# A change to a kernel

A Trainium2 kernel in raw Bass. Each change is traced through the code before it is run; then its result is given, and at the end why.

## The inputs

From the reference program:

~~~python
kernel_name = 'mk_decoder_preln_d4_seqx_r4_be1b2a'
~~~

The reference program's inputs, by name, type and shape:

~~~text
x: float32 [4, 512, 256]
ctx_1024: float32 [4, 64, 256]
fside_BxS2_0: float32 [4, 64]
mask_BxS2_bf1: bool [4, 64]
mask_BxS2_bk0: bool [4, 64]
L0_attn_in_proj_w: float32 [128, 256]
L0_attn_log_decay: float32 [64]
L0_attn_frequency: float32 [64]
L0_attn_coupling: float32 [4, 16, 16]
L0_attn_out_proj_w: float32 [256, 128]
L0_attn_gate_w: float32 [256, 256]
L0_attn_gate_b: float32 [256]
L0_attn_n1_g: float32 [256]
L0_attn_n1_b: float32 [256]
L0_attn_n2_g: float32 [256]
L0_attn_n2_b: float32 [256]
L0_attn_mlp_w1: float32 [1024, 256]
L0_attn_mlp_b1: float32 [1024]
L0_attn_mlp_w2: float32 [256, 1024]
L0_attn_mlp_b2: float32 [256]
L0_xattn_wq: float32 [256, 256]
L0_xattn_bq: float32 [256]
L0_xattn_wk: float32 [256, 256]
L0_xattn_bk: float32 [256]
L0_xattn_wv: float32 [256, 256]
L0_xattn_bv: float32 [256]
L0_xattn_wo: float32 [256, 256]
L0_xattn_bo: float32 [256]
L0_ffn_ln1_g: float32 [256]
L0_ffn_ln1_b: float32 [256]
L0_ffn_w1: float32 [1024, 256]
L0_ffn_b1: float32 [1024]
L0_ffn_ln2_g: float32 [1024]
L0_ffn_ln2_b: float32 [1024]
L0_ffn_w2: float32 [256, 1024]
L0_ffn_b2: float32 [256]
L1_attn_Wq: float32 [256, 128]
L1_attn_bq: float32 [128]
L1_attn_Wk: float32 [256, 128]
L1_attn_bk: float32 [128]
L1_attn_Wv: float32 [256, 128]
L1_attn_bv: float32 [128]
L1_attn_Wg: float32 [256, 128]
L1_attn_bg: float32 [128]
L1_attn_Wo: float32 [128, 256]
L1_attn_bo: float32 [256]
L1_attn_gamma: float32 [256]
L1_attn_beta: float32 [256]
L1_xattn_ln_m_g: float32 [256]
L1_xattn_ln_m_b: float32 [256]
L1_xattn_ln_l_g: float32 [256]
L1_xattn_ln_l_b: float32 [256]
L1_xattn_Wq: float32 [256, 1024]
L1_xattn_Wkv: float32 [256, 2048]
L1_xattn_Wout: float32 [1024, 256]
L1_ffn_Wq: float32 [256, 512]
L1_ffn_bq: float32 [512]
L1_ffn_bn_gamma: float32 [64]
L1_ffn_bn_beta: float32 [64]
L1_ffn_sub_key0: float32 [32, 32]
L1_ffn_sub_key1: float32 [32, 32]
L1_ffn_expert_down: float32 [256, 256]
L1_ffn_expert_up: float32 [256, 256]
L2_attn_Wq: float32 [256, 256]
L2_attn_bq: float32 [256]
L2_attn_Wk: float32 [256, 256]
L2_attn_bk: float32 [256]
L2_attn_Wv: float32 [256, 256]
L2_attn_bv: float32 [256]
L2_attn_Wo: float32 [256, 256]
L2_attn_bo: float32 [256]
L2_attn_attn_scale: float32 [1]
L2_xattn_ln_x_g: float32 [256]
L2_xattn_ln_x_b: float32 [256]
L2_xattn_ln_l_g: float32 [256]
L2_xattn_ln_l_b: float32 [256]
L2_xattn_qn_g: float32 [64]
L2_xattn_kn_g: float32 [64]
L2_xattn_Wq: float32 [256, 1024]
L2_xattn_Wkv: float32 [256, 2048]
L2_xattn_Wout: float32 [1024, 256]
L2_xattn_bout: float32 [256]
L2_ffn_router_w: float32 [8, 256]
L2_ffn_w1: float32 [256, 3072]
L2_ffn_w2: float32 [3072, 256]
L3_attn_w_q: float32 [256, 256]
L3_attn_w_k: float32 [256, 256]
L3_attn_w_v: float32 [256, 256]
L3_attn_w_o: float32 [256, 256]
L3_attn_b_o: float32 [256]
L3_attn_rel_k: float32 [257, 16]
L3_attn_rel_v: float32 [257, 16]
L3_xattn_ln_x_w: float32 [256]
L3_xattn_ln_x_b: float32 [256]
L3_xattn_ln_l_w: float32 [256]
L3_xattn_ln_l_b: float32 [256]
L3_xattn_Wq: float32 [256, 512]
L3_xattn_Wkv: float32 [256, 1024]
L3_xattn_q_scale: float32 [64]
L3_xattn_k_scale: float32 [64]
L3_xattn_Wo: float32 [512, 256]
L3_xattn_ln_o_w: float32 [256]
L3_xattn_ln_o_b: float32 [256]
L3_ffn_Wg: float32 [8, 256]
L3_ffn_W1: float32 [8, 512, 256]
L3_ffn_b1: float32 [8, 512]
L3_ffn_W2: float32 [8, 512, 256]
L3_ffn_b2: float32 [8, 512]
L3_ffn_W3: float32 [8, 256, 512]
L3_ffn_b3: float32 [8, 256]
~~~

## The kernel

This version passes the check below. Parts that the changes do not touch are left out, as marked.

~~~python
from contextlib import ExitStack, contextmanager
import numpy as np
import concourse.bass as bass
from concourse import mybir
F32 = mybir.dt.float32
ALU = mybir.AluOpType
ACT = mybir.ActivationFunctionType
AX = mybir.AxisListType
P = 128
D = 256
KC = D // P
B = 4
# ... lines 13 to 38 left out
class Core:
# ... lines 40 to 44 left out
        sb = self.sb
# ... lines 46 to 51 left out
        self.ps = ctx.enter_context(nc.psum_tensor("psum_banks", [P, 8, 512], F32))
# ... lines 53 to 60 left out
    def load_x(self, sp, b):
        rows = slice(TT * b, TT * b + TT)
        sp.dma_start(self.x[:, rows, :], self.dram["x"][:, rows, :]).then_inc(self.x_loaded[b], 16)
    def fill(self, sp):
        for g in range(GROUPS):
            for n in range(0, SORTED, 8):
                some = min(8, SORTED - n)
# ... lines 68 to 74 stand in the diff
        self.first_row = self.slots_r[mine[0]][0]
        src = self.dram["rows"][:, self.first_row:self.slots_r[mine[-1]][1]]
        self.rows = self.sb("row_vectors", list(src.shape), ctx)
        self.w0["rows"] = Loaded(self.rows, src)
    def side_inputs(self):
        return [w for n, w in self.w0.items() if n != "rows" and not n.startswith("L0_ffn_")]
    def begin_stage(self, n, ctx):
        pre, tiles = STAGE_ROWS[n]
# ... lines 83 to 97 left out
    def weight(self, name, ctx):
        src = self.dram[name]
        return Loaded(self.sb("w_" + name, list(src.shape), ctx, src.dtype), src)
    const = weight
    def load(self, sp, what, late=False):
        for w in what:
            whole = tuple(slice(None) for _ in w.src.shape)
# ... lines 105 to 108 left out
    def sb(self, name, shape, ctx=None, dtype=F32):
        self.used[name] = n = self.used.get(name, 0) + 1
        name = name if n == 1 else f"{name}_{n}"
        return (ctx or self.ctx).enter_context(self.nc.sbuf_tensor(name, shape, dtype))
# ... lines 113 to 117 left out
class Norm:
# ... lines 119 to 121 left out
        self.k, self.twice, self.gain, self.offset, self.tiles, self.rows = k, twice, gain, offset, tiles, rows
# ... lines 123 to 161 left out
    def act(self, act, dst, banks, chunks=KC):
        k, n = self.k, self.rows * self.tiles
        for c in range(chunks):
            act.wait_ge(self.s_turned, c + 1)
            if self.gain is None:
                act.copy(dst[:, c, 0:n], k.ps[:, banks[c], 0:n]).then_inc(self.s_ready, 1)
# ... lines 168 to 172 left out
def batch_tiles(k, b, of=None):
    v = (k.x if of is None else of)[:, :, :].rearrange("p (b t) d -> p b t d", b=B)
    return lambda t: v[:, bass.ds(b, 1), t, :].rearrange("p o d -> p (o d)")
def norm_all(k, st, twice=True, gain=None, offset=None, rows=None, once=None, load=(), later=()):
    nc = k.nc
    xT = k.sb("batches_normed_T", [P, KC, B * T], st)
    with ExitStack() as ts, signals(nc, "stats", "aggregated", "pool_order", "rstd", "normed", "turned",
# ... lines 180 to 185 left out
        with nc.Block() as block:
# ... lines 187 to 239 left out
            def _(act):
                for g in range(B):
                    for c in range(KC):
                        act.wait_ge(turned, KC * g + c + 1)
                        dst, src = xT[:, c, g * T:(g + 1) * T], k.ps[:, KC * g + c, :]
                        if gain is None:
                            act.copy(dst, src).then_inc(ready, 1)
# ... lines 247 to 254 left out
def l0_ffn(k):
# ... lines 256 to 259 left out
    ps = k.ps
    with ExitStack() as st:
# ... lines 262 to 280 left out
        with signals(nc, "stats", "aggr", "shift", "rstd", "normed", "unit_made", "moved", "squared", "square_added", "gain_made", "columns_made",
# ... lines 282 to 373 left out
            def _(pool):
# ... lines 375 to 397 left out
                pool.tensor_copy(b2w[:, :, :], b2.unsqueeze(2).to_broadcast([P, HC, P])).then_inc(columns_made, 1)
# ... lines 399 to 471 left out
def l0_attn(k):
# ... lines 473 to 481 left out
    at = {u: i for i, u in enumerate(units)}
    ps = k.ps
    with ExitStack() as st:
# ... lines 485 to 513 left out
        with signals(nc, "angles_loaded", "in_loaded", "out_loaded", "mlp_loaded", "rows_loaded", "reduced", "magged",
# ... lines 515 to 646 left out
            def _(act):
# ... lines 648 to 677 left out
                for i in range(2):
                    act.wait_ge(out_coupled, i + 1)
                    act.copy(m[:, i, :], ps[:, 6 + i, 0:D]).then_inc(out_moved, 1)
# ... lines 681 to 729 left out
            def _(dve):
# ... lines 731 to 789 left out
                def bias_gate(s):
                    for i in range(2):
                        dve.wait_ge(gate_made, 2 * s + i + 1)
                        dve.tensor_tensor(gt[:, s % 2, 2 * i:2 * i + 2, :],
                                          ps[:, 2 + i, :].rearrange("p (t d) -> p t d", t=2),
                                          gbr.unsqueeze(1).to_broadcast([P, 2, D]), ALU.add).then_inc(gate_biased, 1)
# ... lines 796 to 885 left out
    def __init__(self, dst, pairs, rows, n, add=None, mult=None, row=None, stats=None):
        self.dst, self.pairs, self.rows, self.n, self.stats = dst, pairs, rows, n, stats
        self.add, self.mult, self.row = add, mult, row
def project(k, products, batch=None):
# ... lines 890 to 892 left out
    with signals(k.nc, "made", "act_moved", "dve_moved", "batch_picked", "stats_made") as (
# ... lines 894 to 906 left out
        def _(act):
            for i in on_act:
# ... lines 909 to 911 left out
                if p.mult is None:
                    act.copy(p.dst, out).then_inc(act_moved, 1)
# ... lines 914 to 945 left out
def attend(k, items, heads, ahead=()):
# ... lines 947 to 952 left out
    PB = LAG + 1
    stores = [h for h in range(len(heads)) if heads[h].store is not None]
    with ExitStack() as st, signals(nc, "scored", "maxed", "exped", "inverted", "shared", "turned", "copied",
# ... lines 956 to 959 left out
        prob = k.sb("probs", [P, PB, wmax], st)
        pT = k.sb("probs_T", [P, 2, cmax, T], st)
# ... lines 962 to 977 left out
        with nc.Block() as block:
            @block.tensor
            def _(pe):
                for i in range(N + 4 + LAG):
                    if i < N:
# ... lines 983 to 987 left out
                        last.then_inc(scored, 1)
# ... lines 989 to 998 left out
                    if LAG <= i < N + LAG:
                        j = i - LAG
                        pe.wait_ge(shared, j + 1)
                        if j >= 2:
                            pe.wait_ge(copied, j - 1)
# ... lines 1004 to 1011 left out
                    if i >= 4 + LAG:
                        h, part = (i - 4 - LAG) // 4, (i - 4 - LAG) % 4
                        if part == 0:
                            pe.wait_ge(copied, 4 * h + 4)
# ... lines 1016 to 1018 left out
                            if before:
                                pe.wait_ge(stored, before)
# ... lines 1021 to 1026 left out
            def _(dve):
                o = Order(dve, order)
                for i in range(N + LAG):
                    if i < N:
                        it = items[i]
                        dve.wait_ge(scored, i + 1)
# ... lines 1033 to 1038 left out
                    if i >= LAG:
# ... lines 1040 to 1046 left out
                        dve.tensor_copy(pT[:, h % 2, c0:c1, t * P:(t + 1) * P],
                                        k.ps[:, 4 + j % 2, c0 * P:c1 * P]
                                        .rearrange("p (c q) -> p c q", q=P)).then_inc(copied, 1)
# ... lines 1050 to 1057 left out
            def _(pool):
                for j in range(N):
                    pool.wait_ge(inverted, j + 1)
                    w = prob[:, j % PB, 0:sum(items[j].halves)]
                    pool.tensor_scalar(w, w, inv[:, j % 4:j % 4 + 1], 1.0, ALU.mult, ALU.mult).then_inc(shared, 1)
            @block.scalar
            def _(act):
                for i in range(1, N + 4 + LAG):
# ... lines 1066 to 1074 left out
                    for n in range(4 * i - 4, min(4 * i, len(ahead)), 2):
                        act.wait_ge(ahead_made, n + 1)
                        act.copy(ahead[n].dst, ahead_bank(n)).then_inc(ahead_moved_act, 1)
                    if wide and LAG <= i < N + LAG:
# ... lines 1079 to 1084 left out
                        act.copy(pT[0:n, h % 2, 4, t * P:(t + 1) * P],
                                 turned_place(j, 4)[0:n, :]).then_inc(copied_fifth, 1)
                    if i >= 7 + LAG and (i - 4 - LAG) % 4 == 3:
                        h = (i - 4 - LAG) // 4
                        if heads[h].store is not None:
                            rows, dst = heads[h].store
                            act.wait_ge(valued, h + 1)
                            act.copy(dst, k.ps[rows, 6, :]).then_inc(stored, 1)
def l0_xattn(k):
    nc = k.nc
    NK, H, N = 64, 8, B * TT * KC
    PER = TT * KC
    W = 34
    ps = k.ps
# ... lines 1099 to 1102 left out
    for b in range(1, B):
        n = PER * (b - 1)
        own[n + 1], own[n + 2], own[n + 3], own[n + 6] = ("turn", b, 0), ("turn", b, 1), ("query", b, 0), ("query", b, 1)
    order = [own[n] for n in sorted(own)]
    by_act = [u for u in order if u[0] != "out"]
# ... lines 1108 to 1114 stand in the diff
        mv = k.sb("token_mv", [P, NT, 2], st)
        rs = k.sb("token_rstd", [P, 2, NT], st)
        xr = k.sb("normed", [P, 2, TT, D], st)
# ... lines 1118 to 1124 stand in the diff
        pT = k.sb("probs_T", [P, 2, 4, P], st)
        mx = k.sb("max", [P, 4, H], st)
        inv = k.sb("inv_sum", [P, 4, H], st)
        o = k.sb("attended", [P, 2, 2, D], st)
        oT = k.sb("attended_T", [P, 2, KC, 2 * P], st)
# ... lines 1130 to 1133 left out
        with signals(nc, "stats", "aggr", "shift", "rstd",
                     "normed", "zeroed", "bias_scaled", "shifted", "logged", "first_made", "first_moved", "values_made", "values_set",
                     "keys_set", "unit_made", "unit_moved", "out_made", "scored", "weighted", "maxed", "below", "exped",
                     "turned", "copied", "valued", "inverted", "stored", "biased", "added") as (
                stats, aggr, shift, rstd, normed, zeroed, bias_scaled,
                shifted, logged, first_made, first_moved, values_made, values_set, keys_set, unit_made, unit_moved,
                out_made, scored, weighted, maxed, below, exped, turned, copied, valued, inverted, stored, biased, added), \
                nc.Block() as block:
            @block.tensor
            def _(pe):
# ... lines 1144 to 1148 left out
                def query(bank, b, c):
                    for i in range(KC):
                        last = pe.matmul(bank, wq[:, i, c * P:(c + 1) * P], xT[:, b % 2, i, :], start=i == 0,
                                         stop=i == KC - 1)
                    return last
                def unit(kind, b, c):
# ... lines 1155 to 1167 left out
                    elif kind == "turn_out":
                        pe.wait_ge(stored, PER * b + 4 * c + 4)
# ... lines 1170 to 1174 left out
                    else:
                        pe.wait_ge(unit_moved, moved(("turn_out", b, c)))
                        for t in range(2):
                            for i in range(KC):
                                last = pe.matmul(bank[:, t * D:(t + 1) * D], oT[:, c, i, t * P:(t + 1) * P], wo[:, i, :],
# ... lines 1180 to 1183 left out
                for c in range(KC):
                    for i in range(KC):
                        last = pe.matmul(ps[:, 2 + c, 0:B * NK], wk[:, i, c * P:(c + 1) * P], ctx2[:, i, :, 0, :],
                                         start=i == 0, stop=i == KC - 1)
                    last.then_inc(first_made, 1)
                pe.wait_ge(first_moved, 2)
                for c in range(KC):
                    query(ps[:, 4 + c, :], 0, c).then_inc(first_made, 1)
                for b in range(B):
                    for i in range(KC):
                        last = pe.matmul(ps[:, 6 + b // 2, b % 2 * D:(b % 2 + 1) * D],
                                         ctx2[:, i, b, :, :].rearrange("p s n -> p (s n)"), wv[:, i, :], start=i == 0,
                                         stop=i == KC - 1)
                    if b % 2:
                        last.then_inc(values_made, 1)
# ... lines 1199 to 1214 stand in the diff
                        if j >= 2:
                            pe.wait_ge(copied, j - 1)
                        for a in range(4):
                            last = pe.transpose(ps[:, 3 + j % 2, a * P:(a + 1) * P],
                                                prob[:, j % 4, 2 * a:2 * a + 2, :].rearrange("p h n -> p (h n)"),
                                                k.ident[:, :])
                        last.then_inc(turned, 1)
                    if 3 <= n < N + 3:
                        j = n - 3
                        pe.wait_ge(copied, j + 1)
                        if j >= 2:
                            pe.wait_ge(stored, j - 1)
                        else:
                            pe.wait_ge(values_set, 2 * B)
                        for a in range(4):
                            last = pe.matmul(ps[:, 5 + j % 2, W * a:W * a + W], pT[:, j % 2, a, :],
                                             vb[:, j // PER, 4 * (j % KC) + a, :], start=True, stop=True)
                        last.then_inc(valued, 1)
                    if n in own:
                        unit(*own[n])
            @block.scalar
            def _(act):
                def exp(n):
                    act.wait_ge(below, n + 1)
                    act.activation(prob[:, n % 4, :, :], prob[:, n % 4, :, :], ACT.Exp).then_inc(exped, 1)
                def copy(n):
                    act.wait_ge(turned, n + 1)
                    if n >= 2:
                        act.wait_ge(valued, n - 1)
                    act.copy(pT[:, n % 2, :, :], ps[:, 3 + n % 2, :].rearrange("p (c q) -> p c q", c=4)).then_inc(copied, 1)
                def move(kind, b, c):
                    bank = ps[:, 7, :]
                    act.wait_ge(unit_made, moved((kind, b, c)))
                    if kind == "turn":
                        act.copy(xT[:, b % 2, c, :], bank).then_inc(unit_moved, 1)
                    elif kind == "query":
                        act.activation(qT[:, b % 2, c, :], bank, ACT.Identity, bias=bqs[:, c:c + 1],
                                       scale=0.25).then_inc(unit_moved, 1)
                    else:
                        if b:
                            act.wait_ge(out_made, 2 * b + c - 1)
                        act.copy(oT[:, c, :, :], bank.rearrange("p (c n) -> p c n", c=KC)).then_inc(unit_moved, 1)
                act.wait_ge(shifted, 1)
                act.activation(logw[:, 0, :], logw[:, 0, :], ACT.Ln).then_inc(logged, 1)
                for c in range(KC):
                    act.wait_ge(first_made, c + 1)
                    act.copy(xT[:, 0, c, :], ps[:, c, :]).then_inc(first_moved, 1)
                for c in range(KC):
                    act.wait_ge(first_made, KC + c + 1)
                    act.activation(kT[:, c, :, :], ps[:, 2 + c, 0:B * NK].rearrange("p (b n) -> p b n", b=B),
                                   ACT.Identity, bias=bk[:, c:c + 1]).then_inc(first_moved, 1)
                act.wait_ge(bias_scaled, 1)
                for c in range(KC):
                    act.wait_ge(first_made, 2 * KC + c + 1)
                    act.activation(qT[:, 0, c, :], ps[:, 4 + c, :], ACT.Identity, bias=bqs[:, c:c + 1],
                                   scale=0.25).then_inc(first_moved, 1)
                for n in range(LAST_SLOT + 1):
                    if 1 <= n < N + 1:
                        exp(n - 1)
                    if 2 <= n < N + 2:
                        copy(n - 2)
                    if n in own and own[n][0] != "out":
                        move(*own[n])
            @block.gpsimd
            def _(pool):
                def batch_rstd(b):
                    n = slice(TT * b, TT * b + TT)
                    pool.wait_ge(aggr, TT * (b + 1))
# ... lines 1283 to 1292 stand in the diff
                    pool.tensor_tensor(rows, rows, bo.unsqueeze(1).to_broadcast([P, 2, D]), ALU.add).then_inc(biased, 1)
                pool.memset(vb[:, :, :, :], 0.0).then_inc(zeroed, 1)
                for half in range(2):
                    pool.wait_ge(zeroed, half + 1)
                    pool.memset(vb[NK * half:NK * (half + 1), :, :, 32 + half:33 + half], 1.0).then_inc(zeroed, 1)
# ... lines 1298 to 1312 stand in the diff
                        bias(b, i - 5)
            @block.vector
            def _(dve):
                def tile_stats(t):
                    dve.bn_stats(stat[:, t, :], k.x[:, t, :]).then_inc(stats, 1)
# ... lines 1318 to 1330 left out
                def values(b):
                    dve.wait_ge(values_made, b // 2 + 1)
                    for half in range(2):
                        r = slice(NK * half, NK * (half + 1))
                        dve.tensor_tensor(vb[r, b, :, 16 * half:16 * half + 16],
                                          ps[r, 6 + b // 2, b % 2 * D:(b % 2 + 1) * D].rearrange(
                                              "p (i s d) -> p i s d", s=2, d=16)[:, :, half, :],
                                          bv[r, :].rearrange("p (i s d) -> p i s d", s=2, d=16)[:, :, half, :],
                                          ALU.add).then_inc(values_set, 1)
                def store(n):
                    b, i = n // PER, n % PER
                    h, t, c = i // 4, i // KC % 2, i % KC
                    out = ps[:, 5 + n % 2, 0:4 * W].rearrange("p (a e) -> p a e", e=W)
                    dve.wait_ge(valued, n + 1)
                    dve.reciprocal(inv[:, n % 4, :].rearrange("p (a s) -> p a s", s=2), out[:, :, 32:34]).then_inc(
                        inverted, 1)
                    if b and i % 4 == 0:
                        dve.wait_ge(unit_made, moved(("turn_out", b - 1, h)))
                    dve.wait_ge(inverted, n + 1)
                    dve.tensor_tensor(o[:, h, t, c * P:(c + 1) * P].rearrange("p (a s d) -> p a s d", s=2, d=16),
                                      out[:, :, 0:32].rearrange("p a (s d) -> p a s d", s=2),
                                      inv[:, n % 4, :].rearrange("p (a s) -> p a s", s=2).unsqueeze(3).to_broadcast(
                                          [P, 4, 2, 16]), ALU.mult).then_inc(stored, 1)
# ... lines 1354 to 1362 left out
                dve.tensor_scalar(logw[:, 0, :], logw[:, 0, :], 1e-20, 2.0 ** 20, ALU.add, ALU.mult).then_inc(shifted, 1)
                for t in range(TT):
                    tile_scale(t)
                for t in range(TT, 2 * TT):
                    tile_stats(t)
                tiles_aggr(1)
                dve.wait_ge(logged, 1)
                dve.tensor_scalar(logw[:, 0, :], logw[:, 0, :], -20 * float(np.log(2.0)), None, ALU.add).then_inc(
# ... lines 1371 to 1378 stand in the diff
                for b in range(B):
                    values(b)
                dve.wait_ge(shifted, 2)
                for n in range(LAST_SLOT + 1):
                    b, i = n // PER, n % PER
                    if n < N:
                        dve.wait_ge(scored, n + 1)
                        if n >= 4:
                            dve.wait_ge(turned, n - 3)
                        dve.tensor_tensor(prob[:, n % 4, :, :], ps[:, n % 3, :].rearrange("p (h n) -> p h n", h=H),
                                          logw[:, 0, b * NK:(b + 1) * NK].unsqueeze(1).to_broadcast([P, H, NK]),
                                          ALU.add).then_inc(weighted, 1)
                        dve.wait_ge(weighted, n + 1)
                        if n >= 4:
                            dve.wait_ge(below, n - 3)
                        dve.reduce_max(mx[:, n % 4, :], prob[:, n % 4, :, :], AX.X).then_inc(maxed, 1)
                    if 3 <= n < N + 3:
                        store(n - 3)
                    if b + 2 < B:
# ... lines 1398 to 1408 left out
def l2_attn(k):
    nc = k.nc
    GR, HG, W = 4, 4, 512
# ... lines 1412 to 1414 left out
    with ExitStack() as st:
        wq, wk, wv, wo = (k.weight(n, st) for n in ("L2_padded_Wq", "L2_padded_Wk", "L2_attn_Wv", "L2_padded_Wo"))
# ... lines 1417 to 1425 left out
        qT = k.sb("queries_T", [P, 2, GR, T], st)
        kT = k.sb("keys_T", [P, 2, GR, T], st)
        qm = k.sb("queries_below_max_T", [P, GR, T], st)
        top = k.sb("neg_max", [P, TT, W], st)
        va = k.sb("values_and_ones", [P, 2, TT, W], st)
        pT = k.sb("probs_T", [P, 4, 2, T], st)
# ... lines 1432 to 1434 left out
        ps = k.ps
# ... lines 1436 to 1459 left out
        with signals(nc, "loaded", "ones_set", "stats", "aggr", "shift", "rstd", "normed", "x_turned", "x_moved",
# ... lines 1461 to 1474 left out
            def _(pe):
# ... lines 1476 to 1528 left out
                def score(n):
# ... lines 1530 to 1539 left out
                    last.then_inc(scored, 1)
# ... lines 1541 to 1599 left out
            def _(act):
                def unit(kind, b, i, bank):
                    if kind == "turn":
                        act.wait_ge(x_turned, KC * b + i + 1)
                        act.copy(xT[:, i, :], ps[:, bank, :]).then_inc(x_moved, 1)
# ... lines 1605 to 1619 left out
                for n in range(SLOTS):
# ... lines 1621 to 1623 left out
                    if attend_at(n) and attend_at(n)[1] == 0:
# ... lines 1625 to 1628 left out
                        act.copy(ou[:, q % 2, :], ps[:, 6, :]).then_inc(sums_copied, 1)
# ... lines 1630 to 1679 left out
            def _(dve):
# ... lines 1681 to 1741 left out
                for n in range(SLOTS):
                    b, s = n // PER, n % PER
                    first, second = units_at(n)
                    if n < ITEMS:
                        g, t = s // TT, s % TT
                        dve.wait_ge(scored, n + 1)
# ... lines 1748 to 1781 left out
def latent_attention(k, pre, H, names, unit=None, mask=None, bias_row=None, gain_row=None, offset_row=None):
    nc = k.nc
    NC = 64
    W = H * 64
    A = W // 512
    HALF = (T + NC) // 2
    PAIRS = W // P
    NS = TT * PAIRS
    LAG = 2
    PB = 3
# ... lines 1792 to 1797 left out
    with ExitStack() as st:
        wq, wkv, wo = (k.weight(pre + n, st) for n in ("Wq", "Wkv", w_out))
        kmask = k.weight(mask, st) if mask else None
        ctx2 = k.sb("context_T_twice", [P, KC, B, 2, NC], st)
# ... lines 1802 to 1804 left out
        qT = k.sb("queries_T", [P, 2, PAIRS, T], st)
        kT = k.sb("keys_T", [P, PAIRS, NC + T + NC], st)
        v = k.sb("values", [P, TT, W], st)
        vc = k.sb("context_values", [P, PAIRS, NC], st)
        prob = k.sb("probs", [P, PB, 2 * (T + NC)], st)
        probc = k.sb("context_probs", [P, 2, TT, P], st)
        pT = k.sb("probs_T", [P, 2, 2, TT, T], st)
# ... lines 1812 to 1821 left out
        km = k.sb("key_mask", [P, B * NC], st) if mask else None
# ... lines 1823 to 1858 left out
        with signals(nc, "ctx_stat", "ctx_aggr", "ctx_shift", "ctx_rstd", "ctx_normed", "ctx_turned", "ctx_ready",
# ... lines 1860 to 1876 left out
            def _(sp):
# ... lines 1878 to 1882 left out
                sp.dma_start(wq[:, :, :], wq.src[:, :, :]).then_inc(q_loaded, 16)
                sp.dma_start(wo[:, :, :], wo.src[:, :, :]).then_inc(o_loaded, 16)
            @block.tensor
            def _(pe):
# ... lines 1887 to 1929 left out
                def out_part(b, n, bank):
                    t, part = n // PER_OUT, n % PER_OUT
                    if n == 0:
                        pe.wait_ge(stored, PAIRS * (b + 1))
# ... lines 1934 to 1975 left out
                def turn_probs(b, s):
                    q, t = b * PAIRS + s // 4, s % 4
                    for h in range(2):
# ... lines 1979 to 1982 left out
                        elif n >= 2:
                            pe.wait_ge(copied, 8 * q + 2 * t + h - (2 if n % 9 >= 2 else 1) + 1)
# ... lines 1985 to 1989 left out
                def turn_context_probs(b, s):
# ... lines 1991 to 1995 left out
                    pe.wait_ge(copied, 8 * q + 7)
# ... lines 1997 to 2000 left out
                def attended(b, j, part):
                    q = b * PAIRS + j
                    if part == 0:
                        pe.wait_ge(copied, 8 * q + 8)
                        pe.wait_ge(ctx_copied, q + 1)
                        if q >= 1:
                            pe.wait_ge(stored, q)
# ... lines 2008 to 2036 left out
                for b in range(B):
                    for s in range(NS):
# ... lines 2039 to 2055 left out
                        last.then_inc(scored, 1)
# ... lines 2057 to 2095 left out
            def _(act):
# ... lines 2097 to 2100 left out
                def project(i):
# ... lines 2102 to 2107 left out
                    else:
                        b, j = (i - N0) // NQ, (i - N0) % NQ // 2
                        act.mul(qT[:, b % 2, j, :], k.ps[:, i % 4, :], 0.125).then_inc(act_moved, 1)
# ... lines 2111 to 2126 left out
                def copy_ctx(b, j):
# ... lines 2128 to 2131 left out
                    act.copy(pTc[:, q % 2, :], k.ps[:, 4 + (9 * q + 8) % 2, :]).then_inc(ctx_copied, 1)
                def store(b, j):
                    q = b * PAIRS + j
                    act.wait_ge(valued, q + 1)
                    act.copy(qT[:, b % 2, j, :], k.ps[:, 6, :]).then_inc(stored, 1)
                def value(b, n):
                    t, a = n % (TT + 1), n // (TT + 1)
                    act.wait_ge(value_made, b * NV + n + 1)
                    if t < TT:
                        act.copy(v[:, t, a * 512:(a + 1) * 512], k.ps[:, 7, :]).then_inc(value_moved, 1)
# ... lines 2142 to 2262 left out
            def _(dve):
# ... lines 2264 to 2277 left out
                def project(i):
# ... lines 2279 to 2284 left out
                    else:
                        dve.tensor_copy(kT[:, (i - N0) % NQ // 2, NC:NC + T], k.ps[:, i % 4, :]).then_inc(dve_moved, 1)
# ... lines 2287 to 2306 left out
                def place(b):
# ... lines 2308 to 2312 left out
                    if b:
                        dve.wait_ge(scored, b * NS)
                    dve.tensor_copy(kT[0:64, :, NC + T:NC + T + NC], kc[0:64, :, b, :]).then_inc(placed, 1)
                    dve.tensor_copy(kT[64:128, :, 0:NC], kc[64:128, :, b, :]).then_inc(placed, 1)
# ... lines 2317 to 2319 left out
                def copy_probs(b, s):
# ... lines 2321 to 2323 left out
                    for h in range(2):
                        n = 9 * q + 2 * t + h
                        dve.wait_ge(prob_turned, n + 1)
                        dve.tensor_copy(pT[:, q % 2, h, :, t * P:(t + 1) * P], k.ps[:, 4 + n % 2, :].rearrange(
                            "p (c q) -> p c q", q=P)).then_inc(copied, 1)
# ... lines 2329 to 2371 left out
                if mask:
                    dve.tensor_scalar(km[:, :], kmask[:, 0, :], 1.0, -1.0, ALU.min, ALU.add).then_inc(mask_made, 1)
                    dve.wait_ge(mask_made, 1)
                    dve.tensor_scalar(km[:, :], km[:, :], 1e30, None, ALU.mult).then_inc(mask_made, 1)
# ... lines 2376 to 2379 left out
                for b in range(B):
                    for s in range(NS):
# ... lines 2382 to 2384 left out
                        dve.wait_ge(scored, g + 1)
# ... lines 2386 to 2442 left out
    ps = k.ps
# ... lines 2444 to 2835 left out
def l1_ffn(k):
    nc = k.nc
    NG, KEYS, QC, HEADS, LOW = 16, 32, 4, 8, 8
    ps = k.ps
    with ExitStack() as st:
        wq, down, up = (k.weight(n, st) for n in ("L1_ffn_Wq", "L1_ffn_expert_down", "L1_ffn_expert_up"))
        keys = k.weight("L1_sub_keys", st)
# ... lines 2843 to 2866 left out
        both = k.sb("pair_inverse", [P, 2, HEADS], st)
# ... lines 2868 to 2874 left out
        with signals(nc, "loaded", "stats", "aggr", "shift", "rstd", "normed", "x_turned", "x_moved", "q_projected",
# ... lines 2876 to 2895 left out
            def _(pe):
# ... lines 2897 to 2944 left out
                def sum_pairs(t):
                    if t >= 2:
                        pe.wait_ge(weighted, t - 1)
# ... lines 2948 to 2958 left out
                def outputs(t):
                    pe.wait_ge(weighted, t + 1)
# ... lines 2961 to 3004 left out
            def _(act):
                def move_x(b):
                    for c in range(KC):
                        act.wait_ge(x_turned, KC * b + c + 1)
                        act.copy(xT[:, c, b * T:(b + 1) * T], ps[:, c, :]).then_inc(x_moved, 1)
# ... lines 3010 to 3027 left out
                def copy_scores(t):
                    act.wait_ge(scored, t + 1)
# ... lines 3030 to 3033 left out
                    act.copy(s[:, t % 2, :, 0:KEYS], ps[:, t % 2, :].rearrange("p (g n) -> p g n", g=NG)).then_inc(
                        copied, 1)
                def exps(t):
                    act.wait_ge(copied, t + 1)
# ... lines 3038 to 3123 left out
            def _(dve):
# ... lines 3125 to 3143 left out
                def best_four(t):
                    dve.wait_ge(copied, t + 1)
# ... lines 3146 to 3185 left out
                def weigh(t):
# ... lines 3187 to 3190 left out
                    dve.tensor_tensor(wt[:, t % 2, :, :], ps[:, 2 + t % 2, 0:D].rearrange("p (c n) -> p c n", c=KC),
                                      gel[:, :, t * P:(t + 1) * P], ALU.mult).then_inc(weighted, 1)
# ... lines 3193 to 3200 left out
                dve.tensor_tensor(k2[:, :], keys[:, 0, :], keys[:, 0, :], ALU.mult).then_inc(keys_squared, 1)
# ... lines 3202 to 3212 left out
                dve.tensor_tensor(keys[:, 0, :], keys[:, 0, :], ps[:, 7, 0:P], ALU.mult).then_inc(keys_unit, 1)
# ... lines 3214 to 3252 left out
def l3_attn(k):
    nc = k.nc
    S, RING, BANKS = B, 8, 3
# ... lines 3256 to 3259 left out
    at = {u: i for i, u in enumerate(units)}
    ps = k.ps
    with ExitStack() as st:
        wq, wk, wv, wo = (k.weight("L3_attn_" + n, st) for n in ("w_q", "w_k", "w_v", "w_o"))
# ... lines 3264 to 3272 left out
        qT, kT, vT = (k.sb(n, [P, S, KC, T], st) for n in ("queries_T", "keys_T", "values_T"))
# ... lines 3274 to 3277 left out
        tot = k.sb("sums", [P, S, 2, 16], st)
# ... lines 3279 to 3284 left out
        with signals(nc, "loaded", "stats", "aggr", "shift", "rstd", "normed", "unit_made", "unit_moved",
# ... lines 3286 to 3298 left out
            def _(pe):
# ... lines 3300 to 3316 left out
                def scores(n):
# ... lines 3318 to 3322 left out
                    last.then_inc(scored, 1)
# ... lines 3324 to 3333 left out
                def spread_two(sp, t):
                    first = 8 * sp + 2 * t
                    pe.wait_ge(shares_moved, t + 1)
                    for n in (first, first + 1):
                        if n >= BANKS:
                            pe.wait_ge(weighted, n - BANKS + 1)
# ... lines 3340 to 3393 left out
            def _(act):
                dst = {"turn": xT, "query": qT, "key": kT, "value": vT}
                def move(u):
                    kind, s, c = units[u]
                    act.wait_ge(unit_made, u + 1)
                    act.copy(dst[kind][:, s, c, :], ps[:, 4 + u % 4, :]).then_inc(unit_moved, 1)
                for u in range(len(units)):
                    move(u)
                act.wait_ge(scored, len(pairs))
                for t in range(S):
                    act.copy(sc[:, t, :], ps[:, t, :]).then_inc(scores_moved, 1)
# ... lines 3405 to 3407 left out
                for t in range(S):
                    act.wait_ge(shares_turned, t + 1)
                    act.copy(e[:, t, :], ps[:, t, :]).then_inc(shares_moved, 1)
            @block.gpsimd
            def _(pool):
# ... lines 3413 to 3420 left out
                for s in range(S):
                    pool.wait_ge(normed, TT * (s + 1))
                    for h in range(2):
                        rows = k.x[:, TT * s + 2 * h:TT * s + 2 * h + 2, :]
                        pool.tensor_tensor(rows, rows, bo.unsqueeze(1).to_broadcast([P, 2, D]), ALU.add).then_inc(
                            biased, 1)
                for z in range(8):
                    sp, tp, i = z // 4, z // 2 % 2, z % 2
                    n = 8 * sp + 4 * tp + i
                    pool.wait_ge(weighted, n + 3)
# ... lines 3431 to 3433 left out
            def _(dve):
# ... lines 3435 to 3448 left out
                def multiply(n):
                    s, t = pairs[n]
                    dve.wait_ge(unit_moved, at["key", max(s, t), KC - 1] + 1)
                    if n >= 3:
                        dve.wait_ge(scored, n - 2)
# ... lines 3454 to 3456 left out
                def weigh(n):
# ... lines 3458 to 3462 left out
                    dve.scalar_tensor_tensor(out=av[:, n % RING, :, :], in0=vT[:, t, :, :],
                                             scalar=rv[:, s - t + S - 1:s - t + S],
                                             in1=ps[:, 2 * (n % BANKS):2 * (n % BANKS) + 2, :], op0=ALU.add,
                                             op1=ALU.mult).then_inc(weighted, 1)
# ... lines 3467 to 3519 left out
def sparse_experts(k, router_name, from_sigmoid, up_name, down_name, turn, bias=None):
# ... lines 3521 to 3530 left out
    with ExitStack() as st:
# ... lines 3532 to 3534 left out
        before = k.const("before_token", st)
# ... lines 3536 to 3543 left out
        row = k.sb("gate_row", [P, NT, 14], st)
# ... lines 3545 to 3568 left out
        ps = k.ps
# ... lines 3570 to 3572 left out
        with signals(nc, "stats", "aggr", "shift", "rstd", "normed", "turned", "ready", "scored", "rowed", "picked",
# ... lines 3574 to 3587 left out
            def _(sp):
# ... lines 3589 to 3596 left out
                def load_sorted(c):
# ... lines 3598 to 3601 left out
                    if c == 0:
                        sp.wait_ge(scored, GROUPS)
# ... lines 3604 to 3607 left out
                def store_rows(n):
                    sp.wait_ge(rows_made, n + 1)
                    i = n % SORTED * P
                    sp.dma_start(k.sorted_y[n // SORTED][i:i + P, :], y[:, n % RY, :]).then_inc(stored[n % RY], 16)
# ... lines 3612 to 3622 left out
            def _(pool):
# ... lines 3624 to 3638 left out
                for g in range(GROUPS):
                    for i in range(RY):
                        pool.wait_ge(stored[i], 16 * len(range(i, (g + 1) * SORTED, RY)))
# ... lines 3642 to 3652 left out
            def _(pe):
# ... lines 3654 to 3664 left out
                def route(g):
# ... lines 3666 to 3672 left out
                    last.then_inc(scored, 1)
# ... lines 3674 to 3743 left out
            def _(act):
                for g in range(GROUPS):
                    for half in range(GT // 4):
                        for c in range(KC):
                            bank = KC * half + c
                            act.wait_ge(turned, KC * GT // 4 * g + bank + 1)
                            if g:
                                act.wait_ge(scored, g)
                            act.copy(xT[:, c, 4 * half * P:4 * (half + 1) * P], ps[:, bank, :]).then_inc(ready, 1)
                    t = slice(GT * g, GT * g + GT)
                    if from_sigmoid:
                        act.wait_ge(scored, g + 1)
# ... lines 3756 to 3765 left out
                def move_hidden(n):
# ... lines 3767 to 3769 left out
                    act.copy(hT[:, n % 2, :], ps[:, 4 + n % 2, :]).then_inc(h_moved, 1)
# ... lines 3771 to 3786 left out
            def _(dve):
                o = Order(dve, order)
                BIGP = float(1 << 20)
                def pick(g):
# ... lines 3791 to 3793 left out
                    else:
                        dve.wait_ge(scored, g + 1)
# ... lines 3796 to 3905 left out
                def make_rows(n):
                    dve.wait_ge(down, n + 1)
                    if n >= RY:
                        dve.wait_ge(stored[n % RY], 16 * (n // RY))
# ... lines 3910 to 3976 left out
def program(nc, dram, slots_v, slots_r):
    with ExitStack() as ctx:
# ... lines 3979 to 4017 left out
        with signals(nc, "out_stored") as (stored,), nc.Block() as block:
            @block.sync
            def _(sp):
                sp.dma_start(dram["out"], k.x[:, :, :]).then_inc(stored, 16)
                sp.wait_ge(stored, 16)
def words_of_bools(m):
    return np.broadcast_to(np.repeat(m.view(np.uint8).reshape(1, -1), 4, axis=1).view(np.int32), (P, m.size))
def lay_out(a, arrays):
    f = np.float32
    w = a["L0_attn_in_proj_w"].T
    a["L0_in"] = np.concatenate([w, w[:, 64:], w[:, :64]], axis=1)
    a["L0_freq"] = np.concatenate([a["L0_attn_frequency"]] * 2)
    a["L0_decay"] = np.concatenate([a["L0_attn_log_decay"]] * 2)
    a["re_im_sign"] = np.repeat(np.array([1, -1], f), 64)
# ... lines 4032 to 4040 left out
    ctx = a["ctx_1024"]
    arrays["ctx_T_twice"] = np.ascontiguousarray(
        np.repeat(ctx.reshape(B, 1, 64, KC, P), 2, axis=1).transpose(4, 3, 0, 1, 2))
    arrays["ctx_rows"] = np.ascontiguousarray(ctx.transpose(1, 0, 2))
# ... lines 4045 to 4051 stand in the diff
        a["L2_padded_" + n] = w.reshape(D, 512)
    w = np.zeros((16, 32, D), f)
    w[:, 0:16] = a["L2_attn_Wo"].T.reshape(16, 16, D)
    a["L2_padded_Wo"] = w.reshape(512, D)
    for n, one in (("bq", 0), ("bk", 1)):
# ... lines 4057 to 4060 left out
    arrays["spread_sums"] = np.kron(np.eye(4, dtype=f), (np.arange(32) == 16).astype(f)[:, None] * np.ones((1, 32), f))
    q, c = np.arange(P)[:, None], np.arange(P)[None, :]
    hidden = (q // 64 > c // 64) | ((q // 64 == c // 64) & (c > q))
    arrays["block_mask"] = np.where(hidden, f(-1e30), f(0))
# ... lines 4065 to 4070 left out
    arrays["level_masks"] = np.stack([(j // (2 * h) == u // h) & (j // h % 2 == 0) for h in (1, 2, 4, 8, 16, 32, 64)],
                                     axis=1).astype(f)
    arrays["pair_mean"] = np.tile(np.eye(64, dtype=f) * f(0.5), (2, 2))
    arrays["group_of_32"] = np.repeat(np.eye(4, dtype=f), 32, axis=0)
# ... lines 4075 to 4080 left out
    for n in ("rel_k", "rel_v"):
        arrays[n + "_columns"] = np.ascontiguousarray(np.tile(a["L3_attn_" + n][128 - 3:128 + 4], (1, 8)).T)
    spread = np.repeat(np.eye(16, 32, dtype=f), 16, axis=0).reshape(KC, P, 32)
    arrays["head_rows"] = np.ascontiguousarray(spread.transpose(1, 0, 2))
    arrays["head_spread"] = np.tile(spread.transpose(2, 0, 1), (4, 1, 1))
    arrays["counting"] = np.ascontiguousarray(np.broadcast_to(np.arange(T, dtype=f)[None], (P, T)))
    arrays["before_token"] = (np.arange(P)[:, None] < np.arange(P)[None, :]).astype(f)
    earlier = np.arange(E)[None, :] < np.arange(E)[:, None]
    arrays["before_expert"] = np.ascontiguousarray(np.broadcast_to(earlier.reshape(1, -1), (P, E * E))).astype(f)
    arrays["tile_starts"] = (P * np.arange(SORTED, dtype=f))[None]
# ... lines 4091 to 4104 left out
def kernel(**inputs):
# ... lines 4106 to 4109 left out
    arrays = {"x": np.ascontiguousarray(a["x"].reshape(NT, P, D).transpose(1, 0, 2))}
    lay_out(a, arrays)
    slots_v, slots_r, at = {}, {}, 0
# ... lines 4113 to 4116 left out
    at = 0
# ... lines 4118 to 4125 left out
        arrays[n] = np.ascontiguousarray(w.reshape(w.shape[0] // P, P, w.shape[1]).transpose(1, 0, 2))
# ... lines 4127 to 4133 left out
~~~

## The check

Each version is built for the chip and then run in the instruction-level simulator with its race detector on. The run must end, and the outputs must be finite and agree with the reference within bounds. A version can fail by a data race, a semaphore race, a deadlock, NaN or inf, wrong values, a read of memory that it has not written, or a refusal by the build. The simulator fills memory that was never written with NaN and refuses most reads of bytes that still belong to an earlier tile.

## Change 1, to the kernel above

~~~diff
--- before.py
+++ after.py
@@ -68,7 +68,7 @@
                 sp.dma_start(self.sorted_x[g][n * P:(n + some) * P, :].rearrange("(n p) d -> p n d", p=P),
                              self.zeros[:, :].unsqueeze(1).to_broadcast([P, some, D])).then_inc(self.filled, 16)
     def begin_layer0(self, ctx):
-        names = ["L0_xattn_" + n for n in ("wq", "wk", "wv", "wo")] + ["ctx_T_twice", "head_mask8", "L0_side", "L0_ffn_w1",
+        names = ["L0_xattn_" + n for n in ("wq", "wk", "wv", "wo")] + ["ctx_T_twice", "head_mask2", "L0_side", "L0_ffn_w1",
                                                                        "L0_ffn_w2"]
         self.w0 = {n: self.weight(n, ctx) for n in names}
         mine = [r for r in ROWS if r.startswith("L0_")]
@@ -1108,7 +1108,7 @@
     LAST_SLOT = max(own)
     with ExitStack() as st:
         wq, wk, wv, wo = (k.w0["L0_xattn_" + n] for n in ("wq", "wk", "wv", "wo"))
-        ctx2, mask8, logw = k.w0["ctx_T_twice"], k.w0["head_mask8"], k.w0["L0_side"]
+        ctx2, mask2, logw = k.w0["ctx_T_twice"], k.w0["head_mask2"], k.w0["L0_side"]
         bq, bk = k.vec("L0_xattn_bq"), k.vec("L0_xattn_bk")
         bv, bo = k.row("L0_xattn_bv"), k.row("L0_xattn_bo")
         stat = k.sb("token_stat", [P, NT, 6], st)
@@ -1118,7 +1118,7 @@
         xT = k.sb("normed_T", [P, 2, KC, T], st)
         qT = k.sb("queries_T", [P, 2, KC, T], st)
         kT = k.sb("keys_T", [P, KC, B, NK], st)
-        km = k.sb("keys_by_head", [P, B, 2 * H, NK], st)
+        km = k.sb("keys_by_two_heads", [P, B, KC, 2, NK], st)
         vb = k.sb("values_in_twos", [P, B, H, W], st)
         bqs = k.sb("query_bias_scaled", [P, KC], st)
         prob = k.sb("probs", [P, 4, H, NK], st)
@@ -1199,16 +1199,18 @@
                 for n in range(LAST_SLOT + 1):
                     b, t, c = n // PER, n % PER // KC, n % KC
                     if n < N:
-                        pe.wait_ge(keys_set, 2 * b + c + 1)
+                        pe.wait_ge(keys_set, KC)
                         if b == 0:
                             pe.wait_ge(first_moved, 6)
                         else:
                             pe.wait_ge(unit_moved, moved(("query", b, KC - 1)))
                         if n >= 3:
                             pe.wait_ge(weighted, n - 2)
-                        pe.matmul(ps[:, n % 3, :], qT[:, b % 2, c, t * P:(t + 1) * P],
-                                  km[:, b, H * c:H * c + H, :].rearrange("p h n -> p (h n)"), start=True,
-                                  stop=True).then_inc(scored, 1)
+                        for g in range(4):
+                            r = slice(32 * g, 32 * g + 32)
+                            last = pe.matmul(ps[:, n % 3, P * g:P * g + P], qT[r, b % 2, c, t * P:(t + 1) * P],
+                                             km[r, b, c, :, :].rearrange("p s n -> p (s n)"), start=True, stop=True)
+                        last.then_inc(scored, 1)
                     if 2 <= n < N + 2:
                         j = n - 2
                         pe.wait_ge(exped, j + 1)
@@ -1283,10 +1285,6 @@
                     pool.tensor_scalar(rs[:, 0, n], mv[:, n, 1], EPS, 1.0, ALU.add, ALU.mult).then_inc(shift, 1)
                     pool.wait_ge(shift, b + 1)
                     pool.tensor_tensor(rs[:, 1, n], rs[:, 0, n], k.half[:, 0:TT], ALU.pow).then_inc(rstd, 1)
-                def keys(b, c):
-                    pool.wait_ge(first_moved, 4)
-                    pool.tensor_tensor(km[:, b, H * c:H * c + H, :], kT[:, c, b, :].unsqueeze(1).to_broadcast([P, H, NK]),
-                                       mask8[:, :].unsqueeze(2).to_broadcast([P, H, NK]), ALU.mult).then_inc(keys_set, 1)
                 def bias(b, h):
                     pool.wait_ge(normed, TT * (b + 1))
                     rows = half_rows(b, h)
@@ -1298,15 +1296,12 @@
                 pool.wait_ge(zeroed, 3)
                 batch_rstd(0)
                 batch_rstd(1)
-                pool.wait_ge(keys_set, 2)
                 for n in range(N):
                     b, i = n // PER, n % PER
                     pool.wait_ge(maxed, n + 1)
                     pool.tensor_tensor(prob[:, n % 4, :, :], prob[:, n % 4, :, :],
                                        mx[:, n % 4, :].unsqueeze(2).to_broadcast([P, H, NK]),
                                        ALU.subtract).then_inc(below, 1)
-                    if i in (1, 2) and b + 1 < B:
-                        keys(b + 1, i - 1)
                     if i == 4 and b + 2 < B:
                         batch_rstd(b + 2)
                     if i in (5, 6):
@@ -1371,8 +1366,9 @@
                     shifted, 1)
                 dve.wait_ge(first_moved, 4)
                 for c in range(KC):
-                    dve.tensor_tensor(km[:, 0, H * c:H * c + H, :], kT[:, c, 0, :].unsqueeze(1).to_broadcast([P, H, NK]),
-                                      mask8[:, :].unsqueeze(2).to_broadcast([P, H, NK]), ALU.mult).then_inc(keys_set, 1)
+                    dve.tensor_tensor(km[:, :, c, :, :], kT[:, c, :, :].unsqueeze(2).to_broadcast([P, B, 2, NK]),
+                                      mask2[:, :].unsqueeze(1).unsqueeze(3).to_broadcast([P, B, 2, NK]),
+                                      ALU.mult).then_inc(keys_set, 1)
                 for t in range(TT, 2 * TT):
                     tile_scale(t)
                 dve.wait_ge(zeroed, 3)
@@ -4045,7 +4041,7 @@
     a["L0_side"] = np.broadcast_to(a["fside_BxS2_0"].reshape(1, -1), (P, B * 64))
     a["mask_bf1"] = words_of_bools(a["mask_BxS2_bf1"])
     a["mask_bk0"] = words_of_bools(a["mask_BxS2_bk0"])
-    arrays["head_mask8"] = np.repeat(np.eye(8, dtype=f), 16, axis=0)
+    arrays["head_mask2"] = np.tile(np.repeat(np.eye(2, dtype=f), 16, axis=0), (4, 1))
     for n in ("Wq", "Wk"):
         w = np.zeros((D, 16, 32), f)
         w[:, :, 0:16] = a["L2_attn_" + n].T.reshape(D, 16, 16)
~~~

### Trace

1. Hunks in order.
 (a) `begin_layer0`: the weight name `head_mask8` becomes `head_mask2`.
 (b) `l0_xattn`: the Python name `mask2` replaces `mask8`.
 (c) Buffer `km` goes from `[P, B, 2 * H, NK]` to `[P, B, KC, 2, NK]`.
 (d) PE: the wait on `keys_set` becomes `KC`, and one 512-column matmul with 128 rows becomes four 128-column matmuls on 32-row slices. All four write bank `n % 3`, with one `scored` increment on the last.
 (e) Pool: `keys(b, c)` is removed.
 (f) Pool: `pool.wait_ge(keys_set, 2)` and the `keys` call in the loop are removed.
 (g) DVE: the product for batch 0 becomes a product for all batches, once per chunk.
 (h) `lay_out`: the array `head_mask2` replaces `head_mask8`.

2. (a), (b), (h): who writes the mask? `np.repeat(np.eye(2), 16, axis=0)` is [32, 2], and the tile by `(4, 1)` makes it [128, 2]. `weight` sizes the buffer from `src.shape`, so it is [128, 2], and `mask2[:, :]` indexes two dims. `side_inputs` takes every `w0` entry that is neither `rows` nor `L0_ffn_`, so the new name joins the same list as the old one. The wait that follows that load is in a left-out line. The load group and its consumer engine (DVE) are those of the old mask's first use, and the mask is now read only there. Value: row p has a 1 in column `(p % 32) // 16`.

3. (c): space. Old `km` is 4·16·64·4 = 16384 bytes per partition, new is 4·2·2·64·4 = 4096 bytes. The sum shrinks, so nothing more is needed.

4. (g): shapes. `km[:, :, c, :, :]` is [P, 4, 2, 64] with steps 256, 64, 1. `kT[:, c, :, :]` is [P, 4, 64], and `unsqueeze(2)` plus broadcast gives [P, 4, 2, 64] with steps 64, 0, 1. `mask2[:, :].unsqueeze(1).unsqueeze(3)` is [P, 1, 2, 1], broadcast to steps 0, 1, 0. Each operand has three free dims. The Trainium skill's page on DVE scalar operands names the tensor_tensor layout as three 3-D patterns, and the partition count is carried apart, so the operands fit. All are in SBUF and start at partition 0, so no quadrants differ.

5. (g): is `kT` complete? ACT increments `first_moved` twice for `xT`, then twice for `kT`, then twice for `qT`. `dve.wait_ge(first_moved, 4)` therefore stands behind both `kT` activations, and each writes all B·NK = 256 columns. So batches 1 to 3 of `kT` exist as well as batch 0. That wait is untouched, directly above the changed loop.

6. (d): `keys_set` counts. DVE gives one per chunk, in total 2 = `KC`. Trip n = 0 waits for 2, n = 9 (b = 1, t = 0, c = 1) waits for 2, and n = 31 waits for 2. Two increments from one engine bring every batch and chunk of `km`, and nothing rewrites `km` afterwards. The value 2 cannot be met by anything else, because `keys` on Pool is gone. No printed line waits for more than 2 after the change.

7. (e), (f): did the removed Pool wait protect something else? After it Pool runs `pool.wait_ge(maxed, n + 1)` before touching `prob`, and `maxed` follows `scored` and `weighted`. `bias` waits for `normed`, and `batch_rstd` waits for `aggr`. The removed Pool writes went only to `km`. Could a circular wait arise? DVE's product needs `first_moved` 4, ACT's `kT` copy needs `first_made` 4, and PE issues that before the score loop. No cycle there.

8. (d): values. For g, rows 32g to 32g+31 of chunk c hold heads 2g and 2g+1. Column `P * g + 64 * s + n` is head 2g+s, key n, which matches the `"p (h n) -> p h n"` reading of the bank by DVE. With s = 0 the mask leaves rows 32g to 32g+15, with s = 1 the next sixteen. For g = 3 the columns are 384 to 511, inside the bank of 512. The sums are equal to the earlier 128-row product, whose other rows were multiplied by zero.

9. (d): legality. Stationary `qT[r, ...]` is 32 × 128 and moving `km[r, b, c, :, :]` is 32 × 128, both starting at partition 0, 32, 64 or 96. The TensorE page allows these row starts. The output starts at partition 0 and spans 128 partitions. Four `start=True` matmuls in one bank each clear the has_written bits, but each group is one matmul, so no partial sum is lost.

10. (d): do the four matmuls order themselves? At n = 0 they write `ps[:, 0, 0:128]`, `[128:256]`, `[256:384]` and `[384:512]`, all in bank 0, all four quadrants, from row tiles 0, 32, 64 and 96. The only increment is `last.then_inc(scored, 1)`, and no wait stands between them. The TensorE page says that matmuls on different row groups run concurrently in the array, starting about 4 ns apart. A 128-column stream takes about 53 ns warm, so their writes overlap in time. Starting and finishing in program order does not stop them from being in flight together.

11. What does that overlap mean in one bank? The Trainium skill's PSUM page states that different row tiles cannot access one bank at the same time and that software must synchronise them. Two such writes into one bank × quadrant raise `PSUM_COLLISION` from four fp32 columns on, even at different addresses. Disjoint columns therefore give no safety, and here each tile writes 128 columns. The old code had one 128-row matmul per bank, which could not meet this.

12. Does another line close it? `pe.wait_ge(weighted, n - 2)` orders the reuse of a bank three trips later, for example n = 3 against n = 0, and stands before the four-matmul loop, not inside it. The bank choice `n % 3` does not depend on g. At n = 16 all four go to bank 1, and at n = 31 again to bank 1. The pattern holds on every trip.

13. Neighbours: the transposes to banks 3 and 4, the value matmuls to 5 and 6, and the units in 7 use other banks. The early use of banks 0 to 2 by `xT` and `kT` is behind `first_moved` 6. The only collision is among the four new matmuls.

14. Weighing. Mask, shapes, counts, removed waits and arithmetic all hold. The fault that remains is four row tiles writing one PSUM bank with nothing between them, met at the first score n = 0 and on every later one. The forecast is a PSUM bank conflict reported as a race. The doubt is whether the simulator models concurrent row tiles or treats the PE queue as ordered; in the latter case the values would be right and the version would pass.

Verdict before the run: it fails with a data race (chance of passing: 30 in 100).

### Result

The version failed with a data race.

~~~text
PsumBankConflict: PSUM bank conflict (core 0): PE WRITE(psum_banks) and the earlier PE WRITE(psum_banks) both use PSUM bank 0, partitions 0-31, and nothing orders them: the earlier instruction is PE instruction #364 and engine PE is only synchronized with PE instructions through #355. PSUM collision: two Tensor Engine matmuls from different row tiles (stationary operands at SBUF partitions 0 and 32, tiling mode 32x128) write the same PSUM bank quadrant (partitions 0-127 and 0-127) without ordering. The PE array runs different row tiles of one tiling mode concurrently; on trn2 this is NRT error 1004 (PSUM_COLLISION) at 4 or more fp32 columns per matmul and silently wrong sums at 1-2 columns.
Prior Instruction I-1243 :  PE Matmult wait:S[first_moved]>=6 out=[dt.float32@psum_banks_set:[[4096, 128], [1, 128]]] in=[dt.float32@keys_by_two_heads_set:[[1024, 32], [1, 128]], dt.float32@queries_T_set:[[2048, 32], [1, 128]]] start_tensor_calc=True stop_tensor_calc=True tile_size=(32, 128) tile_position=(0, 0) 
Current Instruction I-1244 :  PE Matmult out=[dt.float32@psum_banks_set+128:[[4096, 128], [1, 128]]] in=[dt.float32@keys_by_two_heads_set+32768:[[1024, 32], [1, 128]], dt.float32@queries_T_set+65536:[[2048, 32], [1, 128]]] start_tensor_calc=True stop_tensor_calc=True tile_size=(32, 128) tile_position=(32, 0) 
~~~

## Trying a fix

Steps 10 and 11 found this fault. The earlier write is `g = 0`, `tile_position=(0, 0)`, at column 0 of bank 0. The current one is `g = 1`, `tile_position=(32, 0)`, at `+128`. Between instructions I-1243 and I-1244 stands no wait. A repair must await each quarter.

~~~diff
--- before.py
+++ after.py
@@ -1134,9 +1134,9 @@
         with signals(nc, "stats", "aggr", "shift", "rstd",
                      "normed", "zeroed", "bias_scaled", "shifted", "logged", "first_made", "first_moved", "values_made", "values_set",
-                     "keys_set", "unit_made", "unit_moved", "out_made", "scored", "weighted", "maxed", "below", "exped",
+                     "keys_set", "unit_made", "unit_moved", "out_made", "scored", "quartered", "weighted", "maxed", "below", "exped",
                      "turned", "copied", "valued", "inverted", "stored", "biased", "added") as (
                 stats, aggr, shift, rstd, normed, zeroed, bias_scaled,
                 shifted, logged, first_made, first_moved, values_made, values_set, keys_set, unit_made, unit_moved,
-                out_made, scored, weighted, maxed, below, exped, turned, copied, valued, inverted, stored, biased, added), \
+                out_made, scored, quartered, weighted, maxed, below, exped, turned, copied, valued, inverted, stored, biased, added), \
                 nc.Block() as block:
             @block.tensor
@@ -1209,6 +1209,10 @@
                         for g in range(4):
                             r = slice(32 * g, 32 * g + 32)
+                            if g:
+                                pe.wait_ge(quartered, 3 * n + g)
                             last = pe.matmul(ps[:, n % 3, P * g:P * g + P], qT[r, b % 2, c, t * P:(t + 1) * P],
                                              km[r, b, c, :, :].rearrange("p s n -> p (s n)"), start=True, stop=True)
+                            if g < 3:
+                                last.then_inc(quartered, 1)
                         last.then_inc(scored, 1)
                     if 2 <= n < N + 2:
~~~

Each trip adds three increments of `quartered`, and `g = 1, 2, 3` wait for `3 * n + g`, so each quarter has completed before the next writes the bank. The last still gives the one `scored` increment, so its readers keep their counts. Neighbouring trips use other banks, and reuse waits on `weighted`. The count ends at 96. The remaining risks are a fault hidden behind the first message and one more semaphore; both look small. Chance of passing: 90 in 100.

The patched version passed the check.

The run confirms that waits between the quarters remove the conflict, and that no second fault stood behind it in this check; the patched version was not run on a chip. The patch cures the fault and gives up the overlap of the four row tiles. "A repair must await each quarter" is too strong: a bank for each row tile would also separate the writes. No other printed place needs mending.

## Why change 1 failed

The deciding rule is on the Trainium skill's PSUM page: different row tiles may not write one bank quadrant unordered. Completion in program order does not keep the writes apart. Before the change, the single 128-row matmul of each score was one row tile and had no partner in its bank.

The hazard is real on a chip: that page reports error 1004 at four or more fp32 columns, and these matmuls write 128. This kernel on a chip is not run.

The trace in hindsight. The forecast was right. Steps 10 to 12 decided it, and they hold. The named pair matches step 10's first two writes.

Recounted: 16384 and 4096 bytes for `km`, 256 columns of `kT`, two `keys_set` increments, and bank 1 at both n = 16 and n = 31 all hold.

Step 14's doubt, whether the simulator models concurrent row tiles, is settled: it does. Step 2 left the wait behind the mask's load to left-out lines. The patched version keeps the mask and the `keys_set` wait as the change wrote them, and it passed.

To carry over. When a full-height matmul is split into matmuls on different 32-row slices, check that row tiles that may be in flight together write different PSUM banks (or quadrants), since disjoint columns of one bank do not separate them; where they share a bank quadrant, a wait or an explicit drain must stand between them.
